# A change to a kernel

A Trainium2 kernel in raw Bass. Each change is traced through the code before it is run; then its result is given, and at the end why.

## The inputs

From the reference program:

~~~python
kernel_name = 'mk_flamingo_gated_d1_seqx_r4_c4e83a'
~~~

The reference program's inputs, by name, type and shape:

~~~text
x: float32 [8, 512, 256]
ctx_1024: float32 [8, 512, 256]
g_xattn: float32 [1]
g_ffn: float32 [1]
L0_xattn_Wq: float32 [256, 256]
L0_xattn_Wk: float32 [256, 256]
L0_xattn_Wv: float32 [256, 256]
L0_xattn_Wo: float32 [256, 256]
L0_ffn_Wg: float32 [256, 8]
L0_ffn_bg: float32 [8]
L0_ffn_W1: float32 [8, 256, 256]
L0_ffn_b1: float32 [8, 256]
L0_ffn_W2: float32 [8, 256, 256]
L0_ffn_b2: float32 [8, 256]
~~~

## The kernel

This version passes the check below. Parts that the changes do not touch are left out, as marked.

~~~python
from contextlib import ExitStack
import concourse.bass as bass
from concourse import mybir
ALU = mybir.AluOpType
ACT = mybir.ActivationFunctionType
AX = mybir.AxisListType
F32 = mybir.dt.float32
BF16 = mybir.dt.bfloat16
I32 = mybir.dt.int32
U32 = mybir.dt.uint32
P = 128
D = 256
KC = D // P
H = 16
EPS = 1e-5
T8 = 8
E = 8
DE = D + E
RING = 8
OUT = 8
EARLY = 2 * RING
SPREAD = 16 * T8
WARM = 7
LATE = 16 * (E // 2) * 3
W1 = KC * D + KC
W1_RING = 4
CAPPED = "an expert in the table is a count of at most E entries, capped at E - 1 where the table is made"
AHEAD = 3
YL_ORDER = (0, 2, 1)
TAB_TURNS = (EARLY // W1_RING - 2, 6)
MEAN, RSTD, TOK = D + E, D + E + 1, D + E + 2
ROW = D + E + 4
C_ID, C_TRI, C_REV, C_BASE, C_TRI8 = 0, P, 2 * P, 2 * P + 8, 2 * P + 16
C_TOK = C_TRI8 + 64
C_NUM = C_TOK + 32
C_BLK = C_NUM + E * 32
C_END = C_BLK + 2
def wait(eng, sem, value):
    if isinstance(value, int) and value <= 0:
        return
    eng.wait_ge(sem, value)
def wait_apart(eng, sem, value, passed):
    if isinstance(value, int) and value <= 0:
        return
    eng.wait_ge(sem, value)
    eng.sem_inc(passed, 1)
class Steps:
    def __init__(self, eng, sem, call, per_call):
        self.eng, self.sem, self.base, self.per, self.at = eng, sem, call * per_call, per_call, 0
    def then(self, ins, passed=None):
        ins.then_inc(self.sem, 1)
        self.at += 1
        assert self.at <= self.per
        if passed is None:
            self.eng.wait_ge(self.sem, self.base + self.at)
        else:
            wait_apart(self.eng, self.sem, self.base + self.at, passed)
def flamingo_block(nc, x, x_t, ctx_t, g_x, g_f, w_kv, w_qg, w_o, wo_t, bg, w1b, w2, b2, consts, out):
    tokens = x.shape[0]
    tiles = tokens // P
    pairs = tiles // 2
    region = P + tokens
    blocks = tiles + E - 1
    last_pair = pairs - 1
    last_batch = pairs // 2 - 1
# ... lines 66 to 68 left out
    rows = nc.dram_tensor("routed_rows", (E * region, ROW), F32).ap()
    with ExitStack() as stack:
        def sb(name, shape, dt=F32):
            return stack.enter_context(nc.sbuf_tensor("sb_" + name, shape, dt))
        def ps(name, shape):
            return stack.enter_context(nc.psum_tensor("ps_" + name, shape, F32))
        def sem(name):
            return stack.enter_context(nc.semaphore(name))
# ... lines 77 to 161 left out
        to = ps("to", [P, 512])
# ... lines 163 to 168 left out
        lap_ps = qo[:, 960:992]
        def rows_of(j):
            return xs[j // 2][:, 2 * (j % 2):2 * (j % 2) + 2, :]
        def row_numbers(m):
            first = 4 if isinstance(m, int) and m == last_batch else 0
            return pos_i[:, first:first + 4]
        def rank_ps(m, first, end):
            bank = av if isinstance(m, int) and m == last_batch - 1 else qo[:, 448:512]
            return bank[:, first:end]
        cst_in, gate_in, late_in = sem("cst_in"), sem("gate_in"), sem("late_in")
        first_in = sem("first_in")
# ... lines 180 to 190 left out
        passed_dve, passed_pool = sem("passed_dve"), sem("passed_pool")
        ln_step, ln_var, ln_pow, qn_done = sem("ln_step"), sem("ln_var"), sem("ln_pow"), sem("qn_done")
        q_done, kv_done, k0_done = sem("q_done"), sem("kv_done"), sem("k0_done")
        yq_out, yk_out, yv_out = sem("yq_out"), sem("yk_out"), sem("yv_out")
        score_done = sem("score_done")
        max_done, sub_done, exp_done = sem("max_done"), sem("sub_done"), sem("exp_done")
        at_done, at_out = sem("at_done"), sem("at_out")
        sum_done, inv_done, rt_done = sem("sum_done"), sem("inv_done"), sem("rt_done")
        av_done = sem("av_done")
        om_done = sem("om_done")
        cn_done, ot_done, ot_out, wo_done = sem("cn_done"), sem("ot_done"), sem("ot_out"), sem("wo_done")
        res_step, res_var, res_pow = sem("res_step"), sem("res_var"), sem("res_pow")
        pick_step, oh_done, rank_done = sem("pick_step"), sem("oh_done"), sem("rank_done")
        pos_step, rank_read, pos_done = sem("pos_step"), sem("rank_read"), sem("pos_done")
        routed = sem("routed")
        pad_in = sem("pad_in")
        tab_step, tab_done, turned = sem("tab_step"), sem("tab_done"), sem("turned")
        left_done, taken_step, lap_step = sem("left_done"), sem("taken_step"), sem("lap_step")
        lap_done, lap_spread = sem("lap_done"), sem("lap_spread")
        xb_in = [sem(f"xb_in{i}") for i in range(RING)]
        w1_done = sem("w1_done")
        xbn_done, xbt_done, xbt_out = sem("xbn_done"), sem("xbt_done"), sem("xbt_out")
        h_done, gelu_done = sem("h_done"), sem("gelu_done")
        y_done, yb_done, yf_done, yl_done = sem("y_done"), sem("yb_done"), sem("yf_done"), sem("yl_done")
        stored = [sem(f"stored{i}") for i in range(OUT)]
        ident = cst[:, C_ID:C_ID + P]
        block = stack.enter_context(nc.Block(no_gpsimd_drain=True))
        def slots(eng, pre, slot, end=None, first=2, last=2, step=2):
            pre()
            for k in range(first):
                slot(k, k % step, k // 2)
            with eng.Fori(0, (pairs - first - last) // step) as turn:
                for k in range(first, first + step):
                    slot(step * turn + k, k % step, step // 2 * turn + k // 2)
            for k in range(pairs - last, pairs - 2 if end else pairs):
                slot(k, k % step, k // 2)
            if end:
                end()
        def has(k, shift):
            return not isinstance(k, int) or 0 <= k + shift < pairs
        def block_slots(eng, slot, skew, first=EARLY):
            with eng.Fori(first // RING, blocks // RING) as turn:
                for q in range(RING):
                    slot(RING * turn + q, q, turn)
            for b in range(blocks - blocks % RING, blocks + skew):
                slot(b, b % RING, b // RING)
        def divide(eng, n):
            eng.wait_ge(om_done, n + 1)
            eng.wait_ge(rt_done, n + 1)
            wait(eng, ot_done, n)
            eng.tensor_tensor(cn[:].rearrange("p u h i -> p h u i"), om[:].rearrange("p h (u i) -> p h u i", u=2),
                              rt[:].rearrange("p (u i) -> p u i", u=2).unsqueeze(1).broadcast_to([P, H, 2, H]),
                              ALU.mult).then_inc(cn_done, 1)
        def landed(sems, q, t, ahead, count):
            return sems[(q + ahead) % 2], count * (t + (q + ahead) // 2 + 1)
        def load_x(eng, n, i, count):
            wait(eng, x_in[i], count)
            eng.dma_start(x_sb[:, bass.ds(2 * n, 2), 0:D], x_v[:, bass.ds(2 * n, 2), :]).then_inc(x_in[i], 16)
        def load_ct(eng, n, i):
            wait(eng, kv_done, n - 1 if not isinstance(n, int) or n > 1 else 0)
            eng.dma_start(ct[i][:].rearrange("p a b c -> p (a b c)"),
                          ctx_t[bass.ds(n, 1)].rearrange("a p f -> p (a f)")).then_inc(ct_in[i], 16)
        def load_xt(eng, n, i):
            wait(eng, q_done, n - 1 if not isinstance(n, int) or n > 1 else 0)
            eng.dma_start(xt[i][:].rearrange("p a b c -> p (a b c)"),
                          x_t[bass.ds(n, 1)].rearrange("a p f -> p (a f)")).then_inc(xt_in[i], 16)
        def spread_k(eng, n, i, blocks_of):
            eng.wait_ge(yk_out, n + 1)
            for t in blocks_of:
                eng.dma_start(kb[i][H * t:H * t + H, t, :], y_k[i][H * t:H * t + H, :]).then_inc(kb_in[i], 16)
        def spread_v(eng, n, i, blocks_of):
            wait(eng, av_done, n - 1 if not isinstance(n, int) or n > 1 else 0)
            eng.wait_ge(yv_out, n + 1)
            for t in blocks_of:
# ... lines 265 to 267 left out
        def _(sp):
            def late_w2(e):
                sp.dma_start(w2_sb[:, bass.ds(e, 2)], w2[:, bass.ds(e, 2)]).then_inc(late_in, 16)
            def late_w1(e):
                sp.dma_start(w1_all[:, bass.ds(e, 2), :], w1b.rearrange("e p f -> p e f")[:, bass.ds(e, 2)]).then_inc(late_in, 16)
# ... lines 273 to 292 left out
            def slot(k, q):
                spread_k(sp, k + 2, q, range(T8))
                spread_v(sp, k + 2, q, range(T8))
# ... lines 296 to 299 left out
            with sp.Fori(1, E // 2 + 1) as turn:
                late_w2(2 * turn - 2)
                slot(2 * turn, 0)
                late_b2(2 * turn - 2)
                slot(2 * turn + 1, 1)
            for k in range(E + 2, pairs - 2):
                late_w1(2 * (k - E - 2))
                spread_k(sp, k + 2, k % 2, range(T8))
                spread_v(sp, k + 2, k % 2, range(0, T8, 2) if k + 2 == last_pair else range(T8))
            def fetch(b, q, turn):
                row = sp.value_load(tab[0:1, 0, bass.ds(b, 1)], min_val=0, max_val=(E - 1) * region + tokens)
                wait(sp, yf_done, b - RING + 1)
                sp.dma_start(xb[q], rows[bass.ds(row, P), :]).then_inc(xb_in[q], 16)
            sp.wait_ge(tab_done, TAB_TURNS[0])
            sp.wait_ge(routed, 32 * (last_pair - 3))
            for b in range(EARLY):
                fetch(b, b % RING, b // RING)
            sp.wait_ge(tab_done, sum(TAB_TURNS))
            sp.wait_ge(routed, 32 * pairs)
            sp.wait_ge(pad_in, 16 * E // 2)
            block_slots(sp, fetch, 0)
            for i in range(OUT):
                sp.wait_ge(stored[i], 16 * ((blocks + OUT - 1 - i) // OUT))
        @block.tensor
        def _(pe):
            def project_kv(n, i, s):
                for kc in range(KC):
                    last = pe.matmul(pr[:, s * 512:(s + 1) * 512], lhsT=ct[i][:, kc, s, :], rhs=wkv[:, :, kc, :],
                                     start=(kc == 0), stop=(kc == KC - 1))
                if s == 1:
                    last.then_inc(kv_done, 1)
            def project_first_k():
                for kc in range(KC):
                    if kc == 0:
                        pe.wait_ge(first_in, 32)
                    else:
                        pe.wait_ge(ct_in[0], 16)
                        pe.wait_ge(wkv_in[0], 16)
# ... lines 338 to 341 left out
            def project_first_v(s):
# ... lines 343 to 345 left out
                if s == 1:
                    last.then_inc(kv_done, 1)
            def project_264(src, w, dst, done, halves=(0, 1)):
                for s in halves:
                    for kc in range(KC):
                        last = pe.matmul(dst[:, s * 512:s * 512 + DE], lhsT=src[:, kc, s, :], rhs=w[:, kc, :],
                                         start=(kc == 0), stop=(kc == KC - 1))
                if 1 in halves:
                    last.then_inc(done, 1)
            def project_q(n, i):
                wait(pe, qn_done, n)
                wait(pe, res_step, 3 * (n - 3) + 1 if not isinstance(n, int) or n > 2 else 0)
                project_264(xt[i], wqg_c, qo, q_done)
            def project_q_last():
                pe.wait_ge(xt_in[1], 16 * (pairs // 2))
                pe.wait_ge(yk_out, pairs)
                pe.wait_ge(yv_out, pairs)
                project_264(xt[1], wqg_c, pr, q_done)
            def scores(n, i):
# ... lines 365 to 413 left out
            def project_o_14(s):
                if s == 0:
                    pe.wait_ge(ot_out, last_pair)
                    pe.wait_ge(qn_done, pairs)
                project_264(ot_14, wog, pr, wo_done, (s,))
            def project_o_15(s):
                if s == 0:
                    pe.wait_ge(ot_out, pairs)
                    pe.wait_ge(res_step, 3 * (last_pair - 2) + 1)
                project_264(ot, wog, qo, wo_done, (s,))
            def ranks(m):
                pe.wait_ge(oh_done, m + 1)
                if isinstance(m, int) and m == last_batch - 1:
                    pe.wait_ge(om_done, pairs)
                pe.matmul(rank_ps(m, 0, 5 * E), lhsT=tri[:], rhs=oh_b[:].rearrange("p s e -> p (s e)"), start=True, stop=False)
                for s in range(4):
                    last = pe.matmul(rank_ps(m, (s + 1) * E, 5 * E), lhsT=ones[:],
                                     rhs=oh_b[:, s].unsqueeze(1).broadcast_to([P, 4 - s, E]), start=False, stop=(s == 3))
                last.then_inc(rank_done, 1)
            def slot(k, q, t):
                pe.wait_ge(*landed(kb_in, q, t, 0, SPREAD))
                scores(k, q)
                if has(k, 2):
                    pe.wait_ge(*landed(ct_in, q, t, 2, 16))
                    pe.wait_ge(yk_out, k + 2)
                    pe.wait_ge(yv_out, k + 2)
                    project_kv(k + 2, q, 0)
                if has(k, -1):
                    transpose_o(k - 1)
                if has(k, 1):
                    pe.wait_ge(*landed(xt_in, q, t, 1, 16))
                    project_q(k + 1, 1 - q)
                transpose_a(k)
                if has(k, 2):
                    project_kv(k + 2, q, 1)
                if has(k, -1):
                    project_o(k - 1)
                if q == 1 and has(k, -3):
                    ranks(t - 1)
                if isinstance(k, int) and k == 0:
                    wo_gates()
                pe.wait_ge(*landed(vb_in, q, t, 0, SPREAD))
                values(k, q)
# ... lines 457 to 463 left out
            def warm():
                pe.wait_ge(const_step, 1)
                for _ in range(WARM):
                    pe.matmul(av[:, 0:P], lhsT=mean_w[:], rhs=mean_w[:], start=True, stop=True)
            def pre():
                warm()
                project_first_k()
                pe.wait_ge(wq_in, 16)
                for kc in range(KC):
                    last = pe.matmul(qo[:, 0:DE], lhsT=mean_w[:], rhs=wqg[:, kc, :], start=(kc == 0), stop=(kc == KC - 1))
                last.then_inc(mean_done, 1)
                pe.wait_ge(wkv_in[1], 16)
                project_first_v(0)
                pe.wait_ge(wqg_ok, 1)
                pe.wait_ge(xt_in[0], 16)
                project_q(0, 0)
                project_first_v(1)
                pe.wait_ge(ct_in[1], 16)
                pe.wait_ge(yk_out, 1)
                project_kv(1, 1, 0)
                pe.wait_ge(yv_out, 1)
                project_kv(1, 1, 1)
                pe.wait_ge(cst_in, 16)
                pe.wait_ge(zero_ok, 1)
            def end():
                n = last_pair - 1
                pe.wait_ge(kb_in[0], SPREAD * (pairs // 2))
                scores(n, 0)
                project_q_last()
                transpose_o(n - 1)
                transpose_a(n)
                project_o_13(0)
                pe.wait_ge(vb_in[0], SPREAD * (pairs // 2))
                values(n, 0)
                pe.wait_ge(kb_in[1], SPREAD * (pairs // 2))
                scores(n + 1, 1)
                transpose_o(n)
                project_o_13(1)
                project_o_14(0)
                transpose_a(n + 1)
                project_o_14(1)
                pe.wait_ge(vb_in[1], SPREAD * (pairs // 2))
                values(n + 1, 1)
                pe.wait_ge(late_in, LATE)
                pe.wait_ge(tab_done, TAB_TURNS[0])
                transpose_b(0, 0)
                transpose_b(1, 1)
                layer1(0, 0, 0)
                transpose_o(n + 1)
                layer1(1, 1, 0)
                transpose_b(2, 0)
                project_o_15(0)
                ranks(last_batch - 1)
                project_o_15(1)
                layer2(0, 0)
                transpose_b(3, 1)
            def transpose_b(b, i):
                pe.wait_ge(xbn_done, b + 1)
                wait(pe, xbt_out, b - 1)
                if isinstance(b, int) and b == 0:
                    pe.wait_ge(res_step, 3 * (last_pair - 1) + 1)
                for kc in range(KC):
                    last = pe.transpose(x_t_ps[i][:, kc * P:(kc + 1) * P], xbn[i][:, kc * P:(kc + 1) * P], ident)
                last.then_inc(xbt_done, 1)
            def layer1(b, q, turn):
                i = q % 2
                pe.wait_ge(xbt_out, b + 1)
                pe.wait_ge(w1_done, b + 1)
                wait(pe, gelu_done, b - 1)
                for ic in range(KC):
                    for kc in range(KC):
                        last = pe.matmul(h_ps[i][:, ic * P:(ic + 1) * P],
                                         lhsT=w1_sb[q % W1_RING][:, kc * D + ic * P:kc * D + (ic + 1) * P],
                                         rhs=xbt[i][:, kc, :], start=(kc == 0), stop=(kc == KC - 1))
                last.then_inc(h_done, 1)
            def layer2(b, i):
                ex = pe.value_load(tab[0:1, 1, bass.ds(b, 1)], min_val=0, max_val=E - 1)
                pe.wait_ge(gelu_done, b + 1)
                if isinstance(b, int) and b > blocks - AHEAD + 1:
                    pe.wait_ge(yf_done, b - 1)
                else:
                    wait(pe, yb_done, b - 1)
                if isinstance(b, int) and b == 0:
                    pe.wait_ge(rank_read, 2 * last_batch)
                if isinstance(b, int) and b == 1:
                    pe.wait_ge(ot_out, pairs)
                parts = y_last if isinstance(b, int) and b == blocks - 1 else [(y_ps[i], 0, D)]
                for dst, first, end in parts:
                    for ic in range(KC):
                        last = pe.matmul(dst, lhsT=ht[i][:, ic, :],
                                         rhs=w2_sb[:, bass.ds(ex, 1), ic, first:end].rearrange("p a d -> p (a d)"),
                                         start=(ic == 0), stop=(ic == KC - 1))
                    last.then_inc(y_done, 1)
            def expert_slot(b, q, turn):
                i = q % 2
                known = isinstance(b, int)
                if not known or b < blocks:
                    layer1(b, q, turn)
                if not known or b > 0:
                    layer2(b - 1, 1 - i)
                if not known or b + 2 < blocks:
                    transpose_b(b + 2, i)
            slots(pe, pre, slot, end)
            for b in range(2, EARLY):
                if b == 5:
                    layer1(5, 5, 0)
                    layer2(4, 0)
                    pe.wait_ge(res_step, 3 * last_pair + 1)
                    ranks(last_batch)
                    transpose_b(7, 1)
                else:
                    expert_slot(b, b % RING, b // RING)
                if b == RING + 6:
                    pe.wait_ge(lap_done, 1)
                    pe.matmul(lap_ps, lhsT=ones[:], rhs=lap_d[:], start=True, stop=True).then_inc(lap_spread, 1)
            block_slots(pe, expert_slot, 1)
        @block.scalar
        def _(act):
            def scale_q(n, src=qo):
                act.wait_ge(q_done, n + 1)
                act.wait_ge(ln_pow, n + 1)
                wait(act, yq_out, n)
                act.copy(x_sb[:, bass.ds(2 * n, 2), D:DE], src[:].rearrange("p (s c) -> p s c", s=2)[:, :, D:DE])
                for s in range(2):
                    last = act.activation(q_n[:, s, :], src[:, 512 * s:512 * s + D], ACT.Copy, scale=rstd[:, s:s + 1])
                last.then_inc(qn_done, 1)
            def exps(n):
                act.wait_ge(sub_done, n + 1)
                act.activation(pe_x[:], pe_x[:], ACT.Exp, scale=float(H) ** -0.5).then_inc(exp_done, 1)
# ... lines 593 to 596 left out
            def copy_ot(n, dst=ot):
                act.wait_ge(ot_done, n + 1)
                if dst is ot:
                    wait(act, wo_done, n if not isinstance(n, int) or n < last_pair else n - 1)
                act.copy(dst[:].rearrange("p k s (c t) -> p k (s c) t", c=4),
                         to[:].rearrange("p (k t b) -> p k b t", k=KC, b=T8)).then_inc(ot_out, 1)
            def slot(k, q, t):
                if has(k, 3):
                    load_ct(act, k + 3, 1 - q)
                if has(k, 2):
                    load_x(act, k + 2, q, 16 * (t + 1))
                    load_xt(act, k + 2, q)
                exps(k)
                if has(k, -1):
                    copy_ot(k - 1)
                if has(k, 1):
                    scale_q(k + 1)
                copy_at(k)
            def pre():
                act.dma_start(wkv[:, 0, 0, :], w_kv[0][:, 0, :]).then_inc(first_in, 16)
                act.dma_start(wkv[:, 0, 1, :], w_kv[0][:, 1, :]).then_inc(wkv_in[0], 16)
                act.dma_start(wkv[:, 1], w_kv[1]).then_inc(wkv_in[1], 16)
                load_x(act, 0, 0, 0)
                act.wait_ge(const_step, 1)
                act.activation(gelu_0[:], mean_w[:, 0:2], ACT.Exp)
                load_x(act, 1, 1, 0)
                act.dma_start(wo_sb, w_o).then_inc(wo_in, 16)
                act.dma_start(wog[:, :, 0:D], wo_t).then_inc(wo_in, 16)
                act.dma_start(gates[:, 0:1], g_x.partition_broadcast(P)).then_inc(gate_in, 16)
                act.dma_start(gates[:, 1:2], g_f.partition_broadcast(P)).then_inc(gate_in, 16)
                act.dma_start(bg_sb[:], bg.partition_broadcast(P)).then_inc(gate_in, 16)
                act.wait_ge(zero_ok, 1)
                act.wait_ge(kb_clear[0], 1)
                spread_k(act, 0, 0, range(4))
                scale_q(0)
                load_ct(act, 2, 0)
                act.wait_ge(vb_clear[0], 1)
                spread_v(act, 0, 0, range(1, T8, 2))
                act.wait_ge(gate_in, 48)
                act.activation(tg[:], gates[:], ACT.Tanh).then_inc(tanh_ok, 1)
            def expert_slot(b, q, turn):
                i = q % 2
                known = isinstance(b, int)
                if not known or b < blocks:
                    gelu(b, q)
                if not known or b + 2 < blocks:
                    copy_xbt(b + 2, i)
                if not known and q == 1:
                    act.wait_ge(tab_done, turn + 1)
                if not known or b + 3 < blocks:
                    copy_w1(b + 3, q + 3)
# ... lines 648 to 663 left out
            def end():
                n = last_pair - 1
                exps(n)
                copy_ot(n - 1)
                copy_at(n)
                scale_q(n + 1, pr)
                spread_v(act, n + 1, 1, range(1, T8, 2))
                copy_ot(n, ot_14)
                exps(n + 1)
                copy_at(n + 1)
                act.activation(gelu_0[:], tg[:], ACT.Gelu)
                act.wait_ge(tab_done, TAB_TURNS[0])
                act.wait_ge(late_in, LATE)
                copy_w1(0, 0)
                copy_xbt(0, 0)
                copy_xbt(1, 1)
                copy_w1(1, 1)
                gelu(0, 0)
                copy_ot(n + 1)
                copy_xbt(2, 0)
                copy_w1(2, 2)
# ... lines 685 to 695 left out
        def _(dve):
# ... lines 697 to 712 left out
            def turn_v(n, i):
                dve.transpose(y_v[i][:].rearrange("p (t h) -> p h t", h=H),
                              pr[:].rearrange("p (s v h j) -> p v h s j", s=2, v=2, h=H)[:, 1]).then_inc(yv_out, 1)
# ... lines 716 to 728 left out
            def scores_of():
                return so[:].rearrange("p (t j) -> p t j", j=H)
            def largest(n):
                dve.wait_ge(score_done, n + 1)
                dve.tensor_reduce(mx[:], scores_of(), AX.X, ALU.max).then_inc(max_done, 1)
# ... lines 734 to 738 left out
            def sums(n):
                dve.wait_ge(exp_done, n + 1)
                dve.tensor_reduce(sm[:], pe_x[:].rearrange("p (t j) -> p t j", j=H), AX.X, ALU.add).then_inc(sum_done, 1)
# ... lines 742 to 746 left out
            def turn_inverse(n):
                dve.wait_ge(inv_done, n + 1)
                wait(dve, cn_done, n)
                dve.transpose(rt[:], rs[:]).then_inc(rt_done, 1)
# ... lines 751 to 754 left out
            def residual(n, j, src=qo):
                if isinstance(n, int) and n == last_pair - 1:
                    dve.wait_ge(routed, 32 * (n - 2))
                else:
                    wait(dve, routed, 32 * (n - 3) if not isinstance(n, int) or n > 3 else 0)
                if isinstance(n, int) and n == 0:
                    dve.wait_ge(tanh_ok, 1)
                dve.wait_ge(wo_done, n + 1)
                dve.scalar_tensor_tensor(rows_of(j)[:, :, 0:DE], src[:].rearrange("p (s c) -> p s c", s=2)[:, :, 0:DE],
                                         tg[:, 0:1], x_sb[:, bass.ds(2 * n, 2), :], ALU.mult, ALU.add).then_inc(res_step, 1)
            def stats_1(n, j):
                dve.wait_ge(res_step, 3 * n + 1)
                for s in range(2):
                    last = dve.bn_stats(st1[:, s, :], rows_of(j)[:, s, 0:D])
                last.then_inc(res_step, 1)
            def stats_2(n, j):
                wait_apart(dve, res_step, 3 * n + 2, passed_dve)
                for s in range(2):
                    last = dve.bn_aggr(rows_of(j)[:, s, MEAN:RSTD + 1], st1[:, s, :])
                last.then_inc(res_step, 1)
            def wide(ap):
                return ap.unsqueeze(1).broadcast_to([P, 4, E])
            def deep(ap):
                return ap.unsqueeze(2).broadcast_to([P, 4, E])
# ... lines 779 to 782 left out
            def pick_2(m):
                dve.wait_ge(pick_step, 6 * m + 1)
                dve.tensor_tensor(lg[:], lg[:], wide(bg_sb[:]), ALU.add).then_inc(pick_step, 1)
            def pick_3(m):
                dve.wait_ge(pick_step, 6 * m + 2)
                dve.tensor_reduce(lm[:], lg[:], AX.X, ALU.max).then_inc(pick_step, 1)
            def pick_4(m):
                dve.wait_ge(pick_step, 6 * m + 3)
                dve.tensor_tensor(le[:], lg[:], deep(lm[:]), ALU.is_equal).then_inc(pick_step, 1)
            def pick_5(m):
                dve.wait_ge(pick_step, 6 * m + 4)
                dve.tensor_tensor(le[:], le[:], wide(cst[:, C_REV:C_REV + E]), ALU.mult).then_inc(pick_step, 1)
            def pick_6(m):
                dve.wait_ge(pick_step, 6 * m + 5)
                dve.tensor_reduce(lw[:], le[:], AX.X, ALU.max).then_inc(pick_step, 1)
            def pick_7(m):
                dve.wait_ge(pick_step, 6 * m + 6)
                wait(dve, rank_done, m)
                dve.tensor_tensor(oh_b[:, 0:4, :], le[:], deep(lw[:]), ALU.is_equal).then_inc(oh_done, 1)
            def read_ranks(m):
                dve.wait_ge(rank_done, m + 1)
                dve.tensor_tensor(rb[:], rank_ps(m, 0, 4 * E).rearrange("p (s e) -> p s e", s=4), wide(base[:]), ALU.add).then_inc(rank_read, 1)
            def place_1(m):
                dve.wait_ge(rank_read, 2 * m + 1)
                dve.tensor_tensor(base[:], rank_ps(m, 4 * E, 5 * E), base[:], ALU.add).then_inc(rank_read, 1)
                dve.tensor_tensor(rb[:], rb[:], oh_b[:, 0:4, :], ALU.mult).then_inc(pos_step, 1)
            def place_2(m):
                dve.wait_ge(pos_step, 2 * m + 1)
                dve.tensor_reduce(pos[:], rb[:], AX.X, ALU.add).then_inc(pos_step, 1)
            def place_3(m):
                dve.wait_ge(pos_step, 2 * m + 2)
                if not isinstance(m, int) or m < last_batch:
                    wait(dve, routed, 64 * m)
                dve.tensor_copy(row_numbers(m), pos[:]).then_inc(pos_done, 1)
            b_num, b_rows = cst[:, C_BLK:C_BLK + 1], cst[:, C_BLK + 1:C_BLK + 2]
            def tab_wait(which, step):
                dve.wait_ge(tab_step, 8 * which + step)
# ... lines 820 to 825 left out
            def tab_2(which):
                tab_wait(which, 1)
                dve.tensor_reduce(nb[:], nbm[:], AX.X, ALU.add).then_inc(tab_step, 1)
# ... lines 829 to 838 left out
            def tab_4(which):
                tab_wait(which, 3)
                dve.tensor_reduce(cum[:, 0, :], cmm[:], AX.X, ALU.add).then_inc(tab_step, 1)
# ... lines 842 to 856 left out
            def tab_8(which):
                tab_wait(which, 7)
                dve.tensor_reduce(tab_f[:, 0, 0:1], at_row[:], AX.X, ALU.add).then_inc(tab_step, 1)
# ... lines 860 to 867 left out
            def taken_1():
                tab_wait(0, 5)
                dve.tensor_scalar(cum_e[:], cum[:], float(EARLY), None, ALU.min).then_inc(taken_step, 1)
            def taken_2():
                dve.wait_ge(taken_step, 1)
                dve.tensor_tensor(taken[:], cum_e[:, 0, :], cum_e[:, 1, :], ALU.subtract).then_inc(taken_step, 1)
# ... lines 874 to 877 left out
            def lap_1():
                dve.wait_ge(tab_done, sum(TAB_TURNS))
                dve.scalar_tensor_tensor(past[:], slack[:], b_rows, mine[:], ALU.add, ALU.mult).then_inc(lap_step, 1)
            def lap_2():
                dve.wait_ge(lap_step, 1)
                dve.tensor_reduce(lap[:], past[:], AX.X, ALU.add).then_inc(lap_step, 1)
            def lap_3():
                dve.wait_ge(lap_step, 2)
                dve.tensor_scalar(lap_d[:], cst[:, C_ID:C_ID + 32], lap[:], None, ALU.mult).then_inc(lap_done, 1)
            def lap_4():
                dve.wait_ge(lap_spread, 1)
                dve.tensor_scalar(skip[:, EARLY:EARLY + 32], lap_ps, b_num, 2.0 * tokens, ALU.is_gt, ALU.mult).then_inc(lap_step, 1)
            def norm_b(b, q, turn):
                i = q % 2
# ... lines 892 to 895 left out
            def experts(b):
                _, four = nc.values_load_multi_w_load_instructions(tab[0:1, 1, bass.ds(b, 4)], engines=[mybir.EngineType.DVE],
                                                                   min_val=0, max_val=E - 1,
                                                                   skip_runtime_bounds_check_because=CAPPED)
                return four
            def finish(b, q, nth, ex):
                i, j = q % 2, q % OUT
                if ex is None:
                    ex = dve.value_load(tab[0:1, 1, bass.ds(b, 1)], min_val=0, max_val=E - 1)
                dve.wait_ge(y_done, b + 1)
                wait(dve, stored[j], 16 * nth)
                dve.tensor_tensor(yo[i][:], y_ps[i],
                                  b2_sb[:, bass.ds(ex, 1), :].rearrange("p a d -> p (a d)"), ALU.add).then_inc(yb_done, 1)
                dve.tensor_tensor(tok_i[j][:], xb[q][:, TOK:TOK + 1], skip[:, bass.ds(b, 1)], ALU.add)
                dve.wait_ge(yb_done, b + 1)
                dve.scalar_tensor_tensor(yf[j], yo[i][:], tg[:, 1:2], xb[q][:, 0:D], ALU.mult, ALU.add).then_inc(yf_done, 1)
            def yl(b):
                return y_q[:].rearrange("p a b h -> p (a b h)")[:, 0:D] if b == blocks - 1 else yo[b % 2][:]
            def prepare(b):
                j = b % OUT
                x_b = xb[b % RING]
                ex = dve.value_load(tab[0:1, 1, b:b + 1], min_val=0, max_val=E - 1)
                if b < blocks - 1:
                    dve.wait_ge(yf_done, b - 1)
                dve.wait_ge(stored[j], 16 * (b // OUT))
                dve.scalar_tensor_tensor(yl(b), b2_sb[:, bass.ds(ex, 1), :].rearrange("p a d -> p (a d)"), tg[:, 1:2],
                                         x_b[:, 0:D], ALU.mult, ALU.add).then_inc(yl_done, 1)
                dve.tensor_tensor(tok_i[j][:], x_b[:, TOK:TOK + 1], skip[:, b:b + 1], ALU.add)
            def finish_ahead(b):
                i, j = b % 2, b % OUT
                dve.wait_ge(yl_done, YL_ORDER.index(b - (blocks - AHEAD)) + 1)
                parts = y_last if b == blocks - 1 else [(y_ps[i], 0, D)]
                for nth, (src, first, end) in enumerate(parts):
# ... lines 929 to 931 left out
            def slot(k, c, t):
                batch = t - 1 if c % 2 == 1 and has(k, -3) else None
                q = c % 2
                j1, j2, rows_b = (c - 1) % 4, (c - 2) % 4, xs[(c - 3) % 4 // 2]
                if has(k, -1):
                    turn_o(k - 1)
                if has(k, -2):
                    stats_1(k - 2, j2)
                    stats_2(k - 2, j2)
                largest(k)
                shift(k)
                sums(k)
                if batch is not None:
                    pick_1(batch, rows_b)
                invert(k)
                if batch is not None:
                    pick_2(batch)
                turn_inverse(k)
                if batch is not None:
                    pick_3(batch)
                    pick_4(batch)
                    pick_5(batch)
                    pick_6(batch)
                    pick_7(batch)
                if has(k, 1):
                    turn_q(k + 1)
                if has(k, 2):
                    stats_x_1(k + 2, q, t + 1)
                    wait_k(q, t)
                    turn_k(k + 2, q)
                if batch is not None:
                    read_ranks(batch)
                    place_1(batch)
                if has(k, 2):
                    stats_x_2(k + 2)
                if batch is not None:
                    place_2(batch)
                if has(k, 2):
                    wait_v(q, t)
                    turn_v(k + 2, q)
                if batch is not None:
                    place_3(batch)
                if isinstance(k, int) and k == 0:
                    setup_late()
                if has(k, -1):
                    residual(k - 1, j1)
            def end():
                n, m = last_pair - 1, last_batch - 1
                turn_o(n - 1)
                stats_1(n - 2, (n - 2) % 4)
                stats_2(n - 2, (n - 2) % 4)
                largest(n)
                shift(n)
                tab_1(0, m)
                sums(n)
                tab_2(0)
                invert(n)
                tab_3(0)
                turn_inverse(n)
                tab_4(0)
                tab_5(0)
                turn_q(n + 1)
                tab_6(0)
                tab_7(0)
                turn_o(n)
                divide(dve, n)
                tab_8(0)
                tab_9(0)
                tab_10(0)
                largest(n + 1)
                shift(n + 1)
                residual(n - 1, (n - 1) % 4)
                stats_1(n - 1, (n - 1) % 4)
                sums(n + 1)
                stats_2(n - 1, (n - 1) % 4)
                invert(n + 1)
                residual(n, n % 4, pr)
                norm_b(0, 0, 0)
                norm_b(1, 1, 0)
                turn_inverse(n + 1)
                stats_1(n, n % 4)
                turn_o(n + 1)
                divide(dve, n + 1)
                stats_2(n, n % 4)
                pick_1(m, xs[m % 2])
                norm_b(2, 2, 0)
                pick_2(m)
                taken_1()
                pick_3(m)
                taken_2()
                pick_4(m)
                taken_3()
                pick_5(m)
                pick_6(m)
                pick_7(m)
                norm_b(3, 3, 0)
                four[:] = experts(0)
                read_ranks(m)
                place_1(m)
                residual(n + 1, (n + 1) % 4)
                place_2(m)
                stats_1(n + 1, (n + 1) % 4)
                place_3(m)
                stats_2(n + 1, (n + 1) % 4)
            def wait_k(q, t):
                dve.wait_ge(*landed(kb_in, q, t, 0, SPREAD))
            def wait_v(q, t):
                dve.wait_ge(*landed(vb_in, q, t, 0, SPREAD))
            def pre():
                dve.memset(mean_w[:], 1.0 / D).then_inc(const_step, 1)
                dve.memset(neg_half[:], -0.5)
                dve.memset(ones[:], 1.0)
                dve.memset(y_q[:, :, 1, :], 0.0)
                dve.memset(at[:, :, 1, :], 0.0).then_inc(zero_ok, 1)
                dve.memset(kb[0][:].rearrange("p t f -> p (t f)"), 0.0).then_inc(kb_clear[0], 1)
                for i in range(2):
                    dve.memset(xs[i][:, :, TOK + 1], 0.0)
                dve.memset(oh_b[:, 4, :], 0.0)
                dve.memset(tab_f[:], 0.0)
                dve.memset(skip[:], 0.0)
                dve.memset(pad_row[:], 0.0).then_inc(const_step, 1)
                turn_first(0)
                dve.wait_ge(wq_in, 16)
                dve.wait_ge(mean_done, 1)
                dve.tensor_tensor(wqg_c[:], wqg[:], qo[:, 0:DE].unsqueeze(1).broadcast_to([P, KC, DE]),
                                  ALU.subtract).then_inc(wqg_ok, 1)
                stats_x_1(0, 0, 0)
                stats_x_2(0)
                turn_first(1)
                stats_x_1(1, 1, 0)
                stats_x_2(1)
                turn_q(0)
                turn_k(1, 1)
                turn_v(1, 1)
                dve.wait_ge(cst_in, 16)
                dve.tensor_copy(tri[:], cst[:, C_TRI:C_TRI + P])
                dve.wait_ge(const_step, 2)
                dve.tensor_copy(base[:], cst[:, C_BASE:C_BASE + E])
                dve.memset(pad_row[:, TOK:TOK + 1], 2.0 * tokens).then_inc(consts_ok, 1)
# ... lines 1071 to 1074 left out
            four = []
            def ahead(b, q, turn):
                if not isinstance(b, int) or b + 3 < blocks:
                    norm_b(b + 3, (q + 3) % RING, turn + (q + 3) // RING)
            def behind(b, q, turn):
                known = isinstance(b, int)
                if q % 4 == 1 and (not known or 1 < b <= blocks - 3):
                    four[:] = experts(b - 1)
                ex = four[(q - 1) % 4] if four and (known or q > 0) else None
                if known and b > blocks - AHEAD:
                    finish_ahead(b - 1)
                elif not known or b > 0:
                    finish(b - 1, (q - 1) % RING, RING // OUT * turn + (q - 1) // OUT, ex)
                if known and blocks - AHEAD <= b < blocks - 1:
                    prepare(b)
                if known and b == blocks - AHEAD:
                    prepare(blocks - 1)
            def expert_slot(b, q, turn):
                ahead(b, q, turn)
                behind(b, q, turn)
            slots(dve, pre, slot, end, first=6, step=4)
            dve.wait_ge(late_in, LATE)
            m = last_batch
            expert_slot(1, 1, 0)
            ahead(2, 2, 0)
            pick_1(m, xs[m % 2])
            pick_2(m)
            pick_3(m)
            behind(2, 2, 0)
            ahead(3, 3, 0)
            pick_4(m)
            pick_5(m)
            pick_6(m)
            behind(3, 3, 0)
            ahead(4, 4, 0)
            pick_7(m)
            behind(4, 4, 0)
            ahead(5, 5, 0)
            read_ranks(m)
            place_1(m)
            place_2(m)
            place_3(m)
            behind(5, 5, 0)
            ahead(6, 6, 0)
            tab_1(1, m + 1)
            tab_2(1)
            behind(6, 6, 0)
            ahead(7, 7, 0)
            tab_2b()
            tab_3(1)
            tab_4(1)
# ... lines 1126 to 1137 left out
            behind(10, 2, 1)
            for b in range(RING + 3, EARLY):
                if b == RING + 4:
                    lap_1()
                    lap_2()
                    lap_3()
                if b == RING + 7:
                    lap_4()
                expert_slot(b, b % RING, b // RING)
            dve.wait_ge(lap_step, 3)
            block_slots(dve, expert_slot, 1)
        @block.gpsimd
        def _(pool):
            def pow_x(n):
                wait(pool, qn_done, n)
                wait_apart(pool, ln_step, 2 * n + 2, passed_pool)
                pool.tensor_scalar(ve[:], mv[:, :, 1], EPS, None, ALU.add).then_inc(ln_var, 1)
                pool.wait_ge(ln_var, n + 1)
                pool.tensor_tensor(rstd[:], ve[:], neg_half[:], ALU.pow).then_inc(ln_pow, 1)
            def pow_x1(n, j):
                wait(pool, res_pow, n)
                wait_apart(pool, res_step, 3 * n + 3, passed_pool)
                pool.tensor_scalar(ve1[:], rows_of(j)[:, :, RSTD], EPS, None, ALU.add).then_inc(res_var, 1)
                pool.wait_ge(res_var, n + 1)
                pool.tensor_tensor(rows_of(j)[:, :, RSTD], ve1[:], neg_half[:], ALU.pow).then_inc(res_pow, 1)
            def route_tile(j, s, batch):
                c = 2 * (j % 2) + s
                pool.indirect_dma_start(rows, bass.IndirectOffsetOnAxis(ap=row_numbers(batch)[:, c:c + 1], axis=0),
                                        rows_of(j)[:, s, :], None).then_inc(routed, 16)
            def route(j, batch):
                wait_apart(pool, pos_done, batch + 1, passed_pool)
                for s in range(2):
                    route_tile(j, s, batch)
            def route_nth(batch, i):
                if i == 0:
                    wait_apart(pool, pos_done, batch + 1, passed_pool)
                route_tile(2 * (batch % 2) + i // 2, i % 2, batch)
            def slot(k, c, t):
                if has(k, -1):
                    divide(pool, k - 1)
                if has(k, -2):
                    pow_x1(k - 2, (c - 2) % 4)
                if has(k, -4):
                    route(c, t - 2)
                if has(k, 2):
                    pow_x(k + 2)
            def end():
                n, m = last_pair - 1, last_batch - 1
                divide(pool, n - 1)
                for j in range(2):
                    route(2 * ((m - 1) % 2) + j, m - 1)
                pow_x1(n - 2, (n - 2) % 4)
                pow_x1(n - 1, (n - 1) % 4)
                pow_x1(n, n % 4)
                for i in range(2):
                    route_nth(m, i)
                pow_x1(n + 1, (n + 1) % 4)
                for i in range(2, 4):
                    route_nth(m, i)
            def pre():
                pool.memset(vb[0][:].rearrange("p t f -> p (t f)"), 0.0).then_inc(vb_clear[0], 1)
                pool.memset(kb[1][:].rearrange("p t f -> p (t f)"), 0.0).then_inc(kb_clear[1], 1)
                pool.wait_ge(zero_ok, 1)
                pow_x(0)
                pool.memset(vb[1][:].rearrange("p t f -> p (t f)"), 0.0).then_inc(vb_clear[1], 1)
                pow_x(1)
            limit = pool.to_reg(tokens - 1)
            def store(b, q, turn):
                j = q % OUT
                if isinstance(b, int) and b >= EARLY:
                    pool.wait_ge(yf_done, b + 1)
                else:
                    wait_apart(pool, yf_done, b + 1, passed_pool)
                pool.indirect_dma_start(out, bass.IndirectOffsetOnAxis(ap=tok_i[j][:, 0:1], axis=0),
                                        yf[j], None, bounds_check=limit, oob_is_err=False).then_inc(stored[j], 16)
            slots(pool, pre, slot, end, first=4, last=4, step=4)
            for b in range(EARLY):
                store(b, b % RING, b // RING)
                if b == 3:
                    for i in range(4):
                        route_nth(last_batch, i)
                        if i % 2 == 1:
                            pool.wait_ge(routed, 32 * pairs - 16 * (3 - i))
                elif b % 2 == 1:
                    pool.wait_ge(stored[(b - 1) % OUT], 16 * ((b - 1) // OUT + 1))
            block_slots(pool, store, 0)
def kernel(x, ctx_1024, g_xattn, g_ffn, L0_xattn_Wq, L0_xattn_Wk, L0_xattn_Wv, L0_xattn_Wo, L0_ffn_Wg,
           L0_ffn_bg, L0_ffn_W1, L0_ffn_b1, L0_ffn_W2, L0_ffn_b2):
    import concourse.bacc as bacc
    import numpy as np
    from concourse.bass_utils import run_bass_kernel_spmd
    a = {k: np.asarray(v) for k, v in locals().items() if k in (
        "x", "ctx_1024", "g_xattn", "g_ffn", "L0_xattn_Wq", "L0_xattn_Wk", "L0_xattn_Wv", "L0_xattn_Wo",
        "L0_ffn_Wg", "L0_ffn_bg", "L0_ffn_W1", "L0_ffn_b1", "L0_ffn_W2", "L0_ffn_b2")}
    shape = a["x"].shape
    tokens = shape[0] * shape[1]
    tiles = tokens // P
    pairs = tiles // 2
    region = P + tokens
    def chunked(w):
        return np.moveaxis(w.reshape(w.shape[:-2] + (KC, P, w.shape[-1])), -3, -2)
    ctx_t = a["ctx_1024"].reshape(P, pairs, 2, KC, P).transpose(1, 4, 3, 2, 0).reshape(pairs, P, KC * 2 * P)
    x_t = a["x"].reshape(P, pairs, 2, KC, P).transpose(1, 4, 3, 2, 0).reshape(pairs, P, KC * 2 * P)
    w_kv = np.stack([chunked(a["L0_xattn_Wk"].T), chunked(a["L0_xattn_Wv"].T)])
    w_qg = chunked(np.concatenate([a["L0_xattn_Wq"].T, a["L0_ffn_Wg"]], axis=1))
    w1 = chunked(a["L0_ffn_W1"]).reshape(E, P, KC * D)
    b1 = a["L0_ffn_b1"].reshape(E, KC, P).transpose(0, 2, 1)
    w1b = np.concatenate([w1, b1], axis=2)
    w2 = chunked(a["L0_ffn_W2"]).transpose(1, 0, 2, 3)
    p = np.arange(P)
    consts = np.zeros((P, C_END), np.float32)
    consts[:, C_ID:C_ID + P] = np.eye(P)
    consts[:, C_TRI:C_TRI + P] = p[:, None] < p[None, :]
    consts[:, C_REV:C_REV + E] = E - np.arange(E)
    consts[:, C_BASE:C_BASE + E] = region * np.arange(E) + P
    consts[:, C_TRI8:C_TRI8 + E * E] = (np.arange(E)[None, :] <= np.arange(E)[:, None]).reshape(-1)
    consts[:, C_TOK:C_TOK + tiles] = tiles * p[:, None] + np.arange(tiles)[None, :]
    consts[:, C_NUM:C_NUM + E * 32] = (region * np.arange(E)[:, None] + P + P * np.arange(32)[None, :]).reshape(-1)
    consts[:, C_BLK:C_BLK + 2] = np.stack([p, P * p], axis=1)
    ins = {
        "x_in": a["x"].reshape(tokens, D), "xt_in_": x_t, "ctx_in": ctx_t, "gx_in": a["g_xattn"], "gf_in": a["g_ffn"],
        "wkv_in": w_kv, "wqg_in": w_qg, "wo_in_": chunked(a["L0_xattn_Wo"]),
        "wot_in": chunked(a["L0_xattn_Wo"].T), "bg_in": a["L0_ffn_bg"], "w1_in_": w1b,
        "w2_in": w2, "b2_in": a["L0_ffn_b2"].reshape(-1), "consts_in": consts,
    }
    ins = {k: np.ascontiguousarray(v) for k, v in ins.items()}
    nc = bacc.Bacc("TRN2", target_bir_lowering=False, num_devices=1)
    aps = [nc.dram_tensor(k, v.shape, mybir.dt.from_np(v.dtype), kind="ExternalInput").ap() for k, v in ins.items()]
    out = nc.dram_tensor("out_rows", (tokens, D), F32, kind="ExternalOutput").ap()
    flamingo_block(nc, *aps, out)
    r = run_bass_kernel_spmd(nc, [ins], core_ids=[0])
    return r.results[0]["out_rows"].reshape(shape)
~~~

## The check

Each version is built for the chip and then run in the instruction-level simulator with its race detector on. The run must end, and the outputs must be finite and agree with the reference within bounds. A version can fail by a data race, a semaphore race, a deadlock, NaN or inf, wrong values, a read of memory that it has not written, or a refusal by the build. The simulator fills memory that was never written with NaN and refuses most reads of bytes that still belong to an earlier tile. The race detector takes semaphore waits and drains, with what follows from them, as order. Queue order serves between TensorE's matmuls and transposes, except in the row-tile case below; on another engine it does not order a compute instruction's write after an earlier compute instruction's read, whatever the distance. It also counts as data races, when nothing orders them, two engines on one PSUM bank and 32-partition quadrant, reads included; two matmuls from different row tiles of one tiling mode into one bank and quadrant; and two Pool instructions in which different Q7 cores both read or both write the same 16 partitions, the cores being counted from each operand's start partition. A wait on an engine's compute instruction covers its earlier compute instructions. Most reads of SBUF or PSUM bytes last written under another tensor's name are refused, padding included.

## Change 1, to the kernel above

~~~diff
--- before.py
+++ after.py
@@ -26,7 +26,7 @@
 W1_RING = 4
 CAPPED = "an expert in the table is a count of at most E entries, capped at E - 1 where the table is made"
 AHEAD = 3
-YL_ORDER = (0, 2, 1)
+YL_ORDER = (2, 0, 1)
 TAB_TURNS = (EARLY // W1_RING - 2, 6)
 MEAN, RSTD, TOK = D + E, D + E + 1, D + E + 2
 ROW = D + E + 4
@@ -567,9 +567,9 @@
             for b in range(2, EARLY):
                 if b == 5:
                     layer1(5, 5, 0)
-                    layer2(4, 0)
                     pe.wait_ge(res_step, 3 * last_pair + 1)
                     ranks(last_batch)
+                    layer2(4, 0)
                     transpose_b(7, 1)
                 else:
                     expert_slot(b, b % RING, b // RING)
@@ -1028,10 +1028,10 @@
                 four[:] = experts(0)
                 read_ranks(m)
                 place_1(m)
+                place_2(m)
+                place_3(m)
                 residual(n + 1, (n + 1) % 4)
-                place_2(m)
                 stats_1(n + 1, (n + 1) % 4)
-                place_3(m)
                 stats_2(n + 1, (n + 1) % 4)
             def wait_k(q, t):
                 dve.wait_ge(*landed(kb_in, q, t, 0, SPREAD))
@@ -1087,7 +1087,7 @@
                     finish(b - 1, (q - 1) % RING, RING // OUT * turn + (q - 1) // OUT, ex)
                 if known and blocks - AHEAD <= b < blocks - 1:
                     prepare(b)
-                if known and b == blocks - AHEAD:
+                if known and b == blocks - AHEAD - 1:
                     prepare(blocks - 1)
             def expert_slot(b, q, turn):
                 ahead(b, q, turn)
@@ -1106,8 +1106,8 @@
             pick_5(m)
             pick_6(m)
             behind(3, 3, 0)
+            pick_7(m)
             ahead(4, 4, 0)
-            pick_7(m)
             behind(4, 4, 0)
             ahead(5, 5, 0)
             read_ranks(m)
@@ -1184,16 +1184,18 @@
             def end():
                 n, m = last_pair - 1, last_batch - 1
                 divide(pool, n - 1)
-                for j in range(2):
-                    route(2 * ((m - 1) % 2) + j, m - 1)
+                route(2 * ((m - 1) % 2), m - 1)
                 pow_x1(n - 2, (n - 2) % 4)
+                route(2 * ((m - 1) % 2) + 1, m - 1)
                 pow_x1(n - 1, (n - 1) % 4)
                 pow_x1(n, n % 4)
-                for i in range(2):
-                    route_nth(m, i)
+                route_nth(m, 0)
                 pow_x1(n + 1, (n + 1) % 4)
-                for i in range(2, 4):
-                    route_nth(m, i)
+                route_nth(m, 1)
+                pool.wait_ge(routed, 64 * m + 16)
+                route_nth(m, 2)
+                route_nth(m, 3)
+                pool.wait_ge(routed, 64 * m + 48)
             def pre():
                 pool.memset(vb[0][:].rearrange("p t f -> p (t f)"), 0.0).then_inc(vb_clear[0], 1)
                 pool.memset(kb[1][:].rearrange("p t f -> p (t f)"), 0.0).then_inc(kb_clear[1], 1)
@@ -1214,13 +1216,17 @@
             for b in range(EARLY):
                 store(b, b % RING, b // RING)
                 if b == 3:
+                    pool.wait_ge(stored[2], 16)
                     for i in range(4):
                         route_nth(last_batch, i)
                         if i % 2 == 1:
                             pool.wait_ge(routed, 32 * pairs - 16 * (3 - i))
                 elif b % 2 == 1:
                     pool.wait_ge(stored[(b - 1) % OUT], 16 * ((b - 1) // OUT + 1))
-            block_slots(pool, store, 0)
+            for b in range(EARLY, blocks):
+                store(b, b % RING, b // RING)
+                if b % 2 == 1 and b < blocks - 3:
+                    pool.wait_ge(stored[(b - 1) % OUT], 16 * ((b - 1) // OUT + 1))
 def kernel(x, ctx_1024, g_xattn, g_ffn, L0_xattn_Wq, L0_xattn_Wk, L0_xattn_Wv, L0_xattn_Wo, L0_ffn_Wg,
            L0_ffn_bg, L0_ffn_W1, L0_ffn_b1, L0_ffn_W2, L0_ffn_b2):
     import concourse.bacc as bacc
~~~

### Trace

1. The diff in order.
 - `YL_ORDER` becomes (2, 0, 1): it sets the `yl_done` counts that `finish_ahead` waits for.
 - PE, b == 5: `ranks(last_batch)` (bank `qo[:, 448:512]`) now precedes `layer2(4, 0)` (`y_ps[0]`).
 - DVE `end`: `place_2(m)` and `place_3(m)` go before `residual(n + 1)`; `pos_i`, `routed`, `pos_done`.
 - DVE `behind`: `prepare(blocks - 1)` moves one slot earlier.
 - DVE: `pick_7(m)` goes before `ahead(4, 4, 0)`; `oh_b`, `oh_done`.
 - Pool `end`: routes are interleaved with `pow_x1`, and waits on `routed` at `64 * m + 16` and `64 * m + 48` are added.
 - Pool stores: a wait on `stored[2]`; the loop for b >= EARLY is unrolled with waits on `stored`.

2. Sizes. `ot_14` and `project_o_15` with `last_pair` give pairs = 16, so tiles = 32, tokens = 4096, blocks = 39, last_pair = 15, last_batch = 7. In `end`, n = 14 and m = 6. EARLY is 16.

3. `YL_ORDER` with `prepare`. Now b = 35 prepares 38, b = 36 prepares 36, b = 37 prepares 37. The index calls give 36 → 2, 37 → 3, 38 → 1, which matches that order. `behind(37)` runs `finish_ahead(36)` after two increments, and `behind(38)` runs `finish_ahead(37)` after three. Is `xb[6]` loaded for block 38? `ahead(35)` runs `norm_b(38)` just before; its body is partly left out, so its `xb_in` wait is unseen, but `ahead` still precedes `prepare`. For `tok_i[6]`, `dve.wait_ge(stored[j], 16 * (b // OUT))` asks 64, which is stores 6, 14, 22 and 30; store 30 needs only `yf_done` 31, reached in `behind(31)`. `prepare(36)` wants `yf_done` 35, given by `finish(34)` in slot 35. Closed by these counts.

4. PE at b = 5. Can `ranks(7)` ahead of `layer2(4)` make a cycle? It waits for `oh_done` 8, from `pick_7(7)`, now before `ahead(4)`. `pick_7` needs `rank_done` 7, from `ranks(6)` in PE `end`, and `pick_step` 48. Neither depends on `layer2(4)`. DVE reaches `finish(4)` only in `behind(5)`, after `read_ranks(7)`, which `ranks(7)` feeds. No cycle.
 Could `layer2(4)` now share a bank with the read in `read_ranks`? The layout lines are left out. `layer2(0)` waits for `rank_read` 14, the reads of `rank_ps(6)` in `av`, and has no wait on `residual(15)`, which reads `qo`. That points to `y_ps[0]` lying with `av`, not `qo`. No fault is shown here.

5. `pick_7` earlier. It overwrites `oh_b[:, 0:4]`, read earlier by `ranks(6)` (closed by `wait(dve, rank_done, m)`) and by `place_1(6)` (its increment is waited for by `place_2(6)`). `le` and `lw` are closed by the `pick_step` wait.

6. DVE `end`. `place_3(6)` waits for `routed` 384 before `residual(15)`. Pool slots route pairs 0 to 9, giving 320; Pool `end` adds `route(2, 5)` and `route(3, 5)`, giving 384. Between them stands `pow_x1(12)`, needing `res_step` 39 from `stats_2(12)`, early in DVE `end`. So 384 is reached, also for `residual(14)`, which asks `32 * (n - 2)` = 384. Pool then needs `pos_done` 7 for `route_nth(6, 0)`, given by `place_3(6)`. `pow_x1(15)` needs `res_step` 48, after `residual(15)`, which asks only 384. No deadlock.

7. The new waits in Pool `end`. `route_nth(6, 0)` issues an indirect DMA with `.then_inc(routed, 16)`, then comes `pow_x1(15)`, which waits for `res_step` and `res_var` and never for `routed`. `route_nth(6, 1)` issues a second DMA on the same semaphore. Before both, `routed` is exactly 384, since `place_3(6)` waited for that. After both, 416 is pending, and the line is `pool.wait_ge(routed, 64 * m + 16)`, or 400. Which DMA brings the count to 400? Either can, or a mix of their per-engine increments. The Trainium skill's page "DMA: Bandwidth & Descriptors" says that two DMAs on one engine and queue are not ordered in completion, and that two DMAs in flight on one semaphore let a partial count pass before the earlier has landed. Is there any order between the two? `pow_x1(15)` depends on `stats_2(15)`, itself on `residual(15)`, asking `routed` 384; nothing awaits the first batch 6 DMA. So different increments can meet this wait.

8. The second new wait repeats it: after `route_nth(6, 2)` and `(6, 3)`, 448 is pending and the wait is for 432, with at least two DMAs possibly still out. Any three of the four complete it.

9. Does the kernel already hold such a partial wait? Residual n in the steady loop asks `32 * (n - 3)`. For even n, `place_3` earlier in the same DVE slot asked `32 * (n - 2)`, so that wait is already met. For odd n, the next pair to be routed opens a batch gated by `pos_done`, which follows a `routed` wait of the same value. `residual(14)` asks 384 rather than 352. At b == 3 the waits are 480 and 512, each equal to everything issued so far. `load_x` awaits the earlier count before reusing `x_in`. Every other printed `routed` wait is thus already met by an earlier wait of its engine, or leaves out only increments that are ordered after the ones it counts, and the two new ones are not.

10. Stores. `pool.wait_ge(stored[2], 16)` comes after store 2. For b = 17 the wait is `stored[0]` at 48: stores 0, 8 and 16. For b = 35 it is `stored[2]` at 80: stores 2, 10, 18, 26 and 34. Each is the full count on its own semaphore, whose next store is gated by `finish` or `prepare` waiting on `stored[j]`. At b == 3, the wait for 480 still equals the total issued. Python integers select the plain `yf_done` wait, and no printed line waits on `passed_pool`.

11. Weighing. The reorderings close with their semaphore counts, and no cycle or overwritten operand appears. The waits for 400 and 432 on `routed` stand with more than one unordered DMA outstanding on that semaphore, whatever the schedule's values. No data is misread through them, since SP waits for 512 and the later users for full counts, so the expected report is a semaphore race at the 400 wait.

Verdict before the run: it fails with a semaphore race (chance of passing: 10 in 100).

### Result

The version failed with a semaphore race.

~~~text
SemaphoreRace: Pool (I-5266) waits for semaphore $166 routed >= 400, which can be met by Pool (I-5254) (incremented it to 400) and also by Pool (I-5263) (incremented it to 416): on hardware the wait may pass after either.
~~~

## Trying a fix

Step 7 found it: the added wait for 64 * m + 16, with m = 6, is the 400 in the message, reachable through I-5254 or I-5263. Step 8 gives its twin at 432. Each wait must count everything issued: 416 and 448.

~~~diff
--- before.py
+++ after.py
@@ -1193,8 +1193,8 @@
                 pow_x1(n + 1, (n + 1) % 4)
                 route_nth(m, 1)
-                pool.wait_ge(routed, 64 * m + 16)
+                pool.wait_ge(routed, 64 * m + 32)
                 route_nth(m, 2)
                 route_nth(m, 3)
-                pool.wait_ge(routed, 64 * m + 48)
+                pool.wait_ge(routed, 64 * m + 64)
             def pre():
                 pool.memset(vb[0][:].rearrange("p t f -> p (t f)"), 0.0).then_inc(vb_clear[0], 1)
~~~

At 416 and 448 no issued increment is left outside the count, and every later one is issued after the wait. Both counts are reached by DMAs already issued, so no cycle arises. The 480 and 512 waits at b == 3 still match. The remaining risk is a fault hidden by the first: likely candidates are the moved `ranks(last_batch)`, whose bank layout is left out, and the earlier `prepare(blocks - 1)`. Their counts close, so passing is likely. Chance of passing: 87 in 100.

The patched version passed the check.

The run confirms that waits for 416 and 448 satisfy the check, together with the moved `ranks`, `place` and `prepare` calls; the patched version was not run on a chip. The patch cures the ambiguity and gives up some overlap: none of the DMAs issued before either wait can stay in flight past it. "Each wait must count everything issued" is too strong: a wait may leave out an increment that is ordered after the increments it counts, and separate semaphores would also do. No run tested either wait alone.

## Why change 1 failed

The deciding rule is the checker's, and the Trainium skill's DMA page supports it: two DMAs in flight on one semaphore can fill each other's count. Before the change, Pool's `end` held no wait on `routed`, and the ones at b == 3 were full counts.

On a chip the early wait could pass before the first DMA lands, but no printed line uses landed rows on its strength; SP waits for 512.

The trace in hindsight. Step 7 decided it, and no order between the two DMAs was there to be found. Step 8's second fault follows by the same count; the message stops before it, and the patched version mends both. The result confirms m = 6, so step 2's sizes hold for it. Step 4's bank argument rested on left-out layout lines and step 3's load of block 38 on the partly left-out `norm_b`; the patched version keeps those reorderings and passed, which settles both doubts for the check.

To carry over. When a wait is added behind DMAs that share one semaphore, compare its value with everything that can be outstanding there. An increment that the wait does not count is safe if it is ordered after the wait, or after the increments that the wait counts; if it is ordered after neither, and no earlier wait of the engine already meets this one, it can meet the wait in place of a counted one. A wait for the full pending count leaves out no increment issued before it.
